# Second context product moved into the step loop, and the last batch's feed-forward tail reordered and split in halves

A Trainium2 kernel in raw Bass, reviewed for correctness before it was run.

## The reference

~~~python
import numpy as np
import jax
import jax.numpy as jnp
def _softmax(x, axis=-1):
    return jax.nn.softmax(x, axis=axis)
def _gelu(x):
    return jax.nn.gelu(x, approximate=True)
def _silu(x):
    return jax.nn.silu(x)
def _sigmoid(x):
    return jax.nn.sigmoid(x)
def _layernorm(x, axis=-1, eps=1e-05):
    m = jnp.mean(x, axis=axis, keepdims=True)
    v = jnp.var(x, axis=axis, keepdims=True)
    return (x - m) / jnp.sqrt(v + eps)
def _scatter_add(tgt, idx, src, axis=0):
    return tgt.at[idx].add(src)
def _segment_sum(src, seg, n):
    return jax.ops.segment_sum(src, seg, n)
kernel_name = 'mk_flamingo_gated_d1_seqx_r8_75d11d'
def setup_inputs(seed: int=0):
    np.random.seed(seed)
    _w = jnp.asarray
    def _rec_inputs():
        import jax
        import jax.numpy as jnp
        _rk = jax.random.key(seed)
        x = -0.0002928 + 1 * jax.random.normal(jax.random.fold_in(_rk, 1), (4, 512, 128), jnp.float32)
        _lenS = 512 - jax.random.randint(jax.random.fold_in(_rk, 7), (4,), 0, max(1, 512 // 4) + 1, jnp.int32)
        _lenS2 = 77 - jax.random.randint(jax.random.fold_in(_rk, 8), (4,), 0, max(1, 77 // 4) + 1, jnp.int32)
        _ctx_1024P = jax.random.normal(jax.random.fold_in(_rk, 11), (4, 16, 128), jnp.float32)
        _ctx_1024c = jax.random.dirichlet(jax.random.fold_in(_rk, 511), 0.3 * jnp.ones((16,), jnp.float32), (4, 77))
        _ctx_1024t = jnp.einsum('bsk,bkd->bsd', _ctx_1024c, _ctx_1024P)
        _ctx_1024t = _ctx_1024t * jax.lax.rsqrt(jnp.mean(jnp.square(_ctx_1024t)) + 1e-12) * 0.953939
        ctx_1024 = 4.13588e-05 + 0.999923 * (_ctx_1024t + 0.3 * jax.random.normal(jax.random.fold_in(_rk, 611), (4, 77, 128), jnp.float32))
        _validS = jnp.arange(512)[None, :] < _lenS[:, None]
        _validS2 = jnp.arange(77)[None, :] < _lenS2[:, None]
        _causal = jnp.tril(jnp.ones((512, 512), dtype=bool))
        mask_BxS2_bk0 = jnp.logical_not(jnp.broadcast_to(_validS2[:, :], (4, 77)))
        _g = jax.random.normal(jax.random.fold_in(_rk, 9001), (2, 1), jnp.float32)
        _g = jnp.sign(_g) * jnp.maximum(jnp.abs(_g), 1.0) + (_g == 0) * 1.0
        g_xattn = _g[0]
        g_ffn = _g[1]
        return (x, ctx_1024, mask_BxS2_bk0, g_xattn, g_ffn)
    x, ctx_1024, mask_BxS2_bk0, g_xattn, g_ffn = _rec_inputs()
    def _L0_xattn_setup():
        import jax, jax.numpy as jnp
        import numpy as np
        D_MODEL = 128
        N_HEAD = 16
        D_H = D_MODEL // N_HEAD
        key = jax.random.key(seed)
        ks = jax.random.split(key, 12)
        B, LQ, LK = (4, 128, 256)
        s = 1.0 / np.sqrt(D_MODEL)
        inp = {'q_input': jax.random.normal(ks[0], (B, LQ, D_MODEL), jnp.float32), 'kv_input': jax.random.normal(ks[1], (B, LK, D_MODEL), jnp.float32), 'key_padding_mask': jax.random.randint(ks[2], (B, LK), 0, 2) > 0, 'W_Q': jax.random.normal(ks[3], (D_MODEL, D_MODEL), jnp.float32) * s, 'b_Q': jnp.zeros((D_MODEL,), jnp.float32), 'W_K': jax.random.normal(ks[4], (D_MODEL, D_MODEL), jnp.float32) * s, 'b_K': jnp.zeros((D_MODEL,), jnp.float32), 'W_V': jax.random.normal(ks[5], (D_MODEL, D_MODEL), jnp.float32) * s, 'b_V': jnp.zeros((D_MODEL,), jnp.float32), 'W_O': jax.random.normal(ks[6], (D_MODEL, D_MODEL), jnp.float32) * s, 'b_O': jnp.zeros((D_MODEL,), jnp.float32)}
        return inp
    _L0_xattn_all = _L0_xattn_setup()
    _L0_xattn_in = {k: v for k, v in _L0_xattn_all.items() if k in ('W_Q', 'b_Q', 'W_K', 'b_K', 'W_V', 'b_V', 'W_O', 'b_O')}
    del _L0_xattn_all
    def _L0_ffn_setup():
        import jax, jax.numpy as jnp
        import numpy as np
        B, S, D = (2, 128, 128)
        E, K, F, FS = (8, 2, 64, 128)
        key = jax.random.key(seed)
        ks = jax.random.split(key, 9)
        s = lambda k, shape, fan: jax.random.normal(k, shape, jnp.float32) * fan ** (-0.5)
        return {'x': jax.random.normal(ks[0], (B, S, D), jnp.float32), 'Wr': s(ks[1], (D, E), D), 'Wg': s(ks[2], (E, D, F), D), 'Wu': s(ks[3], (E, D, F), D), 'Wd': s(ks[4], (E, F, D), F), 'Sg': s(ks[5], (D, FS), D), 'Su': s(ks[6], (D, FS), D), 'Sd': s(ks[7], (FS, D), FS), 'expert_bias': jnp.zeros((E,), jnp.float32)}
    _L0_ffn_all = _L0_ffn_setup()
    _L0_ffn_in = {k: v for k, v in _L0_ffn_all.items() if k in ('Wr', 'Wg', 'Wu', 'Wd', 'Sg', 'Su', 'Sd', 'expert_bias')}
    del _L0_ffn_all
    return {'x': x, 'ctx_1024': ctx_1024, 'mask_BxS2_bk0': mask_BxS2_bk0, 'g_xattn': g_xattn, 'g_ffn': g_ffn, 'L0_xattn_W_Q': _L0_xattn_in['W_Q'], 'L0_xattn_b_Q': _L0_xattn_in['b_Q'], 'L0_xattn_W_K': _L0_xattn_in['W_K'], 'L0_xattn_b_K': _L0_xattn_in['b_K'], 'L0_xattn_W_V': _L0_xattn_in['W_V'], 'L0_xattn_b_V': _L0_xattn_in['b_V'], 'L0_xattn_W_O': _L0_xattn_in['W_O'], 'L0_xattn_b_O': _L0_xattn_in['b_O'], 'L0_ffn_Wr': _L0_ffn_in['Wr'], 'L0_ffn_Wg': _L0_ffn_in['Wg'], 'L0_ffn_Wu': _L0_ffn_in['Wu'], 'L0_ffn_Wd': _L0_ffn_in['Wd'], 'L0_ffn_Sg': _L0_ffn_in['Sg'], 'L0_ffn_Su': _L0_ffn_in['Su'], 'L0_ffn_Sd': _L0_ffn_in['Sd'], 'L0_ffn_expert_bias': _L0_ffn_in['expert_bias']}
def reference(x, ctx_1024, mask_BxS2_bk0, g_xattn, g_ffn, L0_xattn_W_Q, L0_xattn_b_Q, L0_xattn_W_K, L0_xattn_b_K, L0_xattn_W_V, L0_xattn_b_V, L0_xattn_W_O, L0_xattn_b_O, L0_ffn_Wr, L0_ffn_Wg, L0_ffn_Wu, L0_ffn_Wd, L0_ffn_Sg, L0_ffn_Su, L0_ffn_Sd, L0_ffn_expert_bias):
    import jax
    import jax.numpy as jnp
    def _L0_xattn_ref(q_input, kv_input, key_padding_mask, W_Q, b_Q, W_K, b_K, W_V, b_V, W_O, b_O):
        import jax, jax.numpy as jnp
        import numpy as np
        D_MODEL = 128
        N_HEAD = 16
        D_H = D_MODEL // N_HEAD
        B, LQ, _ = q_input.shape
        LK = kv_input.shape[1]
        q = q_input @ W_Q + b_Q
        k = kv_input @ W_K + b_K
        v = kv_input @ W_V + b_V
        q = q.reshape(B, LQ, N_HEAD, D_H).transpose(0, 2, 1, 3)
        k = k.reshape(B, LK, N_HEAD, D_H).transpose(0, 2, 1, 3)
        v = v.reshape(B, LK, N_HEAD, D_H).transpose(0, 2, 1, 3)
        sim = jnp.einsum('bhqd,bhkd->bhqk', q, k) / jnp.sqrt(jnp.float32(D_H))
        neg_inf = jnp.finfo(sim.dtype).min
        mask = key_padding_mask[:, None, None, :]
        sim = jnp.where(mask, neg_inf, sim)
        attn = jax.nn.softmax(sim, axis=-1)
        out = jnp.einsum('bhqk,bhkd->bhqd', attn, v)
        out = out.transpose(0, 2, 1, 3).reshape(B, LQ, D_MODEL)
        return out @ W_O + b_O
    def _L0_ffn_ref(x, Wr, Wg, Wu, Wd, Sg, Su, Sd, expert_bias):
        import jax, jax.numpy as jnp
        import numpy as np
        B, S, D = (2, 128, 128)
        E, K, F, FS = (8, 2, 64, 128)
        b, s, d = x.shape
        xf = x.reshape(-1, d)
        T = xf.shape[0]
        logits = xf @ Wr + expert_bias
        top_v, top_i = jax.lax.top_k(logits, K)
        probs = jax.nn.softmax(top_v, axis=-1)
        rw = jnp.zeros_like(logits).at[jnp.arange(T)[:, None], top_i].set(probs)
        gate = jnp.einsum('td,edf->tef', xf, Wg)
        up = jnp.einsum('td,edf->tef', xf, Wu)
        h = jax.nn.silu(gate) * up
        eo = jnp.einsum('tef,efd->ted', h, Wd)
        out = jnp.einsum('te,ted->td', rw, eo)
        out = out + jax.nn.silu(xf @ Sg) * (xf @ Su) @ Sd
        return out.reshape(b, s, d)
    x = x + jnp.tanh(g_xattn[0]) * _L0_xattn_ref(_layernorm(x, axis=-1), ctx_1024, mask_BxS2_bk0, L0_xattn_W_Q, L0_xattn_b_Q, L0_xattn_W_K, L0_xattn_b_K, L0_xattn_W_V, L0_xattn_b_V, L0_xattn_W_O, L0_xattn_b_O)
    x = x + jnp.tanh(g_ffn[0]) * _L0_ffn_ref(_layernorm(x, axis=-1), L0_ffn_Wr, L0_ffn_Wg, L0_ffn_Wu, L0_ffn_Wd, L0_ffn_Sg, L0_ffn_Su, L0_ffn_Sd, L0_ffn_expert_bias)
    return x
_drawn_inputs = setup_inputs
def setup_inputs(seed=0):
    import zlib
    import numpy as np
    out = dict(_drawn_inputs(seed))
    spreads = {'L0_xattn_b_Q': (0.0, 0.1),
     'L0_xattn_b_K': (0.0, 0.1),
     'L0_xattn_b_V': (0.0, 0.1),
     'L0_xattn_b_O': (0.0, 0.1),
     'L0_ffn_expert_bias': (0.0, 0.1)}
    factors = {}
    for name, (base, spread) in spreads.items():
        noise = np.random.default_rng([zlib.crc32(name.encode()), seed]).standard_normal(out[name].shape)
        drawn = base * np.exp(spread * noise) if base else spread * noise
        out[name] = jnp.asarray(drawn.astype(out[name].dtype))
    for name, factor in factors.items():
        out[name] = (out[name] * factor).astype(out[name].dtype)
    return out
~~~

## The kernel before

This version passed the check below.

Parts that the change does not touch are left out, as marked.

~~~python
from contextlib import ExitStack
import concourse.bass as bass
from concourse import mybir
F32 = mybir.dt.float32
F32R = mybir.dt.float32r
U8 = mybir.dt.uint8
ALU = mybir.AluOpType
ACT = mybir.ActivationFunctionType
AX = mybir.AxisListType
P = 128
B = 4
S = 512
D = 128
NT = S // P
H = 16
DH = D // H
LK = 77
G = 4
HG = H // G
GR = HG * DH
TERMS = 3
KR = TERMS * GR
MR = 2 * HG
GK = HG * LK
HALF = 2 * GK
NC = 5
CH = 2 * NC
GS = 436
E = 8
FE = 64
EC = E * FE // P
FC = EC + 1
EPS = 1e-5
QB = 3
PR = 4
HR = 4
LAG = 2
CHUNKS = CH * B
FFN = FC * B
MAXIMA = G * NT
MAX_RUNS = [(MAXIMA // 2, 0, [3, 3, 2]), (0, 3, [3, 3, 4, 3, 3]), (0, 10, [3, 3, 2, 2, 2, 2, 2]), (0, 20, [3, 3, 2, 2, 2, 2, 2])]
def chunk_rows(c):
    return min(P, HALF - P * c)
def kx_parts(half, c):
# ... lines 45 to 47 left out
    if P * c + chunk_rows(c) > GK:
        parts.append((2 * half + 1, 2 * half * GS + P + P * c))
    return parts
STEP = {
    "ln1_stats": [None, None, 0, 7], "ln1_apply": [None, None, 1, 9],
    "t1": [None, None, 2, 12], "xnt": [None, None, 2, 12], "q": [None, None, 3, 13],
    "qh": [None, None, 3, 13], "ql": [None, None, 4, 14],
    "k": [None, None, 4, 14], "kx": [None, 1, 5, 15], "v": [None, 3, 6, 16], "vr": [0, 4, 7, 17],
    "split_max": [3, 8, 17, 27], "mt": [3, 8, 17, 27],
    "inverse0": [7, 17, 27, 37], "normalise0": [8, 18, 28, 38], "inverse1": [12, 22, 32, None], "normalise1": [13, 23, 33, 42],
    "project": [14, 24, 34, 44], "residual": [15, 25, 35, 45], "ln2": [17, 27, 37, 46], "t2": [18, 28, 38, 47],
    "x2h": [18, 28, 38, 47], "x2l": [19, 29, 39, 47], "logits": [20, 30, 40, 48], "sum": [21, 31, 41, 48], "pick": [21, 31, 44, 49],
    "weights": [24, 34, 47, 52], "rt": [26, 36, 49, 54],
    "indicator": [8, 18],
    "wo": [1], "bo": [3], "bias": [4],
}
KX_BESIDE = [None, 4, 1, 1]
def due(stage, step):
    return [b for b, at in enumerate(STEP[stage]) if at == step]
def max_due(step):
    pairs = []
    for b, (before, start, run) in enumerate(MAX_RUNS):
        if start <= step < start + len(run):
            done = before + sum(run[:step - start])
            pairs += [(b, n) for n in range(done, done + run[step - start])]
    return pairs[:(len(pairs) + 1) // 2], pairs[(len(pairs) + 1) // 2:]
def repeats_due(step):
    return [(b, i) for b in range(B) for i in range(3) if STEP["vr"][b] is not None and STEP["vr"][b] + i == step]
def drain_order():
    order = [("k", 0)] + [("mx", 0, n) for n in range(MAXIMA // 2)] + [("first_mt",), ("k", 1), ("v", 0)]
    for step in range(CHUNKS + FFN):
        if step >= CHUNKS:
            order.append(("up", step - CHUNKS))
        early, late = max_due(step)
        order += [("mx", b, n) for b, n in early]
        for stage in ("mt", "k", "v"):
            order += [(stage, b) for b in due(stage, step)]
        order += [("vr", b, i) for b, i in repeats_due(step)]
        order += [("rt", b) for b in due("rt", step)]
        order += [("mx", b, n) for b, n in late]
    return order
DRAIN = {use: n for n, use in enumerate(drain_order())}
CHUNK_ORDER = [FC - 1] + list(range(EC))
def build(nc, x, ctx, mask, mask_t, g_att, g_ffn, w_q, b_q, b_qx, w_k, b_k, w_v, b_v, w_o, b_o,
          w_r, w_g, w_u, w_d, s_g, s_u, s_d, e_bias, out):
    with ExitStack() as stack:
        def sb(name, shape, dt=F32):
            return stack.enter_context(nc.sbuf_tensor(name, shape, dt))
        def ps(name):
            return stack.enter_context(nc.psum_tensor(name, [P, 512], F32))
        def sem(name):
            return stack.enter_context(nc.semaphore(name))
        X = sb("X", [P, B, NT, D])
        XR = sb("XR", [P, B, NT, D])
        CTX = sb("CTX", [LK, B, D])
        MASK8 = sb("MASK8", [LK, B, LK], U8); MASKT = sb("MASKT", [LK, B], U8)
        WQ = sb("WQ", [D, D]); WK = sb("WK", [D, D]); WV = sb("WV", [D, D]); WO = sb("WO", [D, D])
        BQ = sb("BQ", [D, 1]); BV = sb("BV", [D, 1]); BO = sb("BO", [P, D])
        BK = sb("BK", [KR, G]); BQX = sb("BQX", [KR, G])
        GATES = sb("GATES", [P, 2]); TG = sb("TG", [P, 2])
        WR = sb("WR", [D, E]); EB = sb("EB", [P, E])
        WGU = sb("WGU", [D, 2, FC * P])
        WD = sb("WD", [P, FC, D])
        ID = sb("ID", [P, P])
        NEG_HALF = sb("NEG_HALF", [P, NT]); EULER = sb("EULER", [P, NT])
        RANK = sb("RANK", [P, E])
        WKX = sb("WKX", [D, G, TERMS, GR])
        WOG = sb("WOG", [D, D])
        BVB = sb("BVB", [D, P])
        BIAS = sb("BIAS", [P, D])
        SEL = sb("SEL", [LK, 3, LK], F32R)
        BD = sb("BD", [P, NC, H // 2, DH])
        MK = sb("MK", [KR, HG])
        MI = sb("MI", [P, HG])
        MIH = sb("MIH", [H, H // 2])
        SELE0 = sb("SELE0", [2 * E, E])
        SELE = sb("SELE", [2 * E, E, FE], F32R)
        WGUH = sb("WGUH", [D, 2, FC * P], F32R); WGUL = sb("WGUL", [D, 2, FC * P], F32R)
        WRX = sb("WRX", [D, 2, E], F32R)
        WDG = sb("WDG", [P, FC, D])
        INV = sb("INV", [LK, B, LK]); RV = sb("RV", [LK, B])
        NV = sb("NV", [LK, B]); NV1 = sb("NV1", [LK, B]); RNV = sb("RNV", [LK, B])
        VC = sb("VC", [LK, B]); ALLM = sb("ALLM", [LK, B]); VE = sb("VE", [LK, B])
        AI = sb("AI", [LK, B, 2, LK])
        CT = sb("CT", [D, B, 2, LK])
        ST1 = sb("ST1", [P, B, NT, 6]); MV1 = sb("MV1", [P, B, NT, 2])
        VE1 = sb("VE1", [P, B, NT]); RS1 = sb("RS1", [P, B, NT])
        XN = sb("XN", [P, 2, NT, D]); XNT = sb("XNT", [D, 2, S])
        QH = sb("QH", [D, 2, S], F32R); QL = sb("QL", [D, 2, S], F32R)
        QX = sb("QX", [KR + MR, QB, G, S], F32R)
        KF = sb("KF", [KR, 2, G, LK]); KS = sb("KS", [KR, 2, G, LK], F32R)
        KX = sb("KX", [KR + MR, QB, G * GS], F32R)
        VF = sb("VF", [LK, 2, 2, D // 2])
        VRH = sb("VRH", [LK, 2, 4, D // 2], F32R); VRL = sb("VRL", [LK, 2, 2, D // 2], F32R)
        VBD = sb("VBD", [P, QB, NC, 2, P])
        MX = sb("MX", [P, B, NT, H])
        MHL = sb("MHL", [P, B, NT, G, 2, HG], F32R)
        MT = sb("MT", [2 * H, 2, S], F32R)
        PROB = sb("PROB", [P, PR, S])
        LD = sb("LD", [P, S]); RD = sb("RD", [P, S])
        AT = sb("AT", [D, S])
# ... lines 149 to 152 left out
        WQX = PROB[:, 0, 0:TERMS * D].rearrange("p (g j r) -> p g j r", g=G, j=TERMS)
        LG = sb("LG", [P, B, NT, E]); LG2 = sb("LG2", [P, B, NT, E])
        EQ = sb("EQ", [P, B, 2, NT, E]); CA = sb("CA", [P, B, 2, NT, E]); OH = sb("OH", [P, B, 2, NT, E])
        M12 = sb("M12", [P, B, 2, NT]); RK = sb("RK", [P, B, 2, NT])
        DM = sb("DM", [P, B, NT]); EX = sb("EX", [P, B, NT]); SM = sb("SM", [P, B, NT])
        W1 = sb("W1", [P, B, NT]); W2 = sb("W2", [P, B, NT])
        RA = sb("RA", [P, B, NT, E]); RB = sb("RB", [P, B, NT, E]); RW = sb("RW", [P, B, NT, E])
        RHL = sb("RHL", [P, B, NT, 2, E], F32R)
        RWT = sb("RWT", [2 * E, B, S], F32R)
        MT0, IND = RWT[:, B - 2:B], X2L[0:H].rearrange("p b s -> p (b s)")[:, S:S + HALF]
        AR = sb("AR", [P, 2, S])
        SL, HID, OUT = XNT, PROB, XN
# ... lines 165 to 194 left out
        tanh_ready = sem("tanh_ready"); ind_ready = sem("ind_ready")
        xnt_ready = sem("xnt_ready"); qh_ready = sem("qh_ready"); kx_ready = sem("kx_ready")
        exp_ready = sem("exp_ready"); ln_ready = sem("ln_ready"); rd_ready = sem("rd_ready")
        x2h_ready = sem("x2h_ready"); silu_ready = sem("silu_ready")
        filled = sem("filled")
        t1_done = sem("t1_done"); q_done = sem("q_done"); bo_done = sem("bo_done")
        s_done = sem("s_done"); pv_done = sem("pv_done");
        o_done = sem("o_done"); t2_done = sem("t2_done"); lg_done = sem("lg_done");
        gate_done = sem("gate_done"); rw_done = sem("rw_done"); y_chunk = sem("y_chunk"); y_done = sem("y_done")
        PREP_MK, PREP_MI, PREP_MIH, PREP_SELE0, PREP_SEL, PREP_SELE, PREP_AI, PREP_AI2, PREP_WO, PREP_BVB = range(1, 11)
        CONST_ID, CONST_PAD, CONST_BD, CONST_RANK = 1, 2, 4, 5
        Q0_BANK = [sring[0], sring[1], acc[0], acc[1]]
        block = stack.enter_context(nc.Block())
        def tok(ap, b):
            return ap.rearrange("b (p t) d -> b p t d", t=NT)[b]
        def col(ap):
            return ap.rearrange("(p o) -> p o", o=1)
        def on_all(ap, n):
            return ap.rearrange("(o k) -> o k", o=1).to_broadcast([n, ap.shape[0]])
        @block.sync
        def _(sp):
            sp.dma_start(X[:, 0], tok(x, 0)).then_inc(d_x[0], 16)
            sp.dma_start(MASK8[:], mask.rearrange("(o b) k -> o b k", o=1).to_broadcast([LK, B, LK])).then_inc(d_mask, 16)
            sp.dma_start(MASKT[:], mask_t).then_inc(d_mask, 16)
            sp.dma_start(CTX[:], ctx.rearrange("b k d -> k b d")).then_inc(d_ctx, 16)
            sp.dma_start(X[:, 1], tok(x, 1)).then_inc(d_x[1], 16)
            sp.dma_start(WV[:], w_v).then_inc(d_wv, 16)
            sp.dma_start(BQ[:], col(b_q)).then_inc(d_bq1, 16)
            sp.dma_start(X[:, 2], tok(x, 2)).then_inc(d_x[2], 16)
            sp.dma_start(X[:, 3], tok(x, 3)).then_inc(d_x[3], 16)
            def send_q(b):
                if b >= QB:
                    sp.wait_ge(s_done, CH * (b - QB + 1))
                sp.wait_ge(qh_ready, b)
                for term, src in enumerate((QH, QH, QL)):
                    if src is QL:
                        sp.wait_ge(ql_ready, b)
                    for g in range(G):
                        rows = slice(GR * g, GR * g + GR)
                        sp.dma_start(QX[GR * term:GR * term + GR, b % QB, g, :].bitcast(F32),
                                     src[rows, b % 2, :].bitcast(F32)).then_inc(d_q[b], 16)
            def send_max(b):
                if b >= QB:
                    sp.wait_ge(s_done, CH * (b - QB + 1))
                sp.wait_ge(drained, DRAIN[("mt", b)] + 1)
                for g in range(G):
                    sp.dma_start(QX[KR:KR + MR, b % QB, g, :].bitcast(F32),
                                 MT[MR * g:MR * g + MR, b % 2, :].bitcast(F32)).then_inc(d_m[b], 16)
            sp.dma_start(WGU[:, 0, 0:EC * P].rearrange("d (e f) -> d e f", e=E), w_g.rearrange("e d f -> d e f")).then_inc(d_ffn, 16)
            sp.dma_start(WGU[:, 1, 0:EC * P].rearrange("d (e f) -> d e f", e=E), w_u.rearrange("e d f -> d e f")).then_inc(d_ffn, 16)
            sp.dma_start(WGU[:, 0, EC * P:], s_g).then_inc(d_ffn, 16)
            sp.dma_start(WGU[:, 1, EC * P:], s_u).then_inc(d_ffn, 16)
            sp.dma_start(WD[:, 0:EC, :], w_d.rearrange("(c e) f d -> (e f) c d", c=EC)).then_inc(d_ffn, 16)
            sp.dma_start(WD[:, EC, :], s_d).then_inc(d_ffn, 16)
            sp.dma_start(WR[:], w_r).then_inc(d_ffn, 16)
            send_q(1)
            for now in range(CHUNKS):
                for b in due("q", now):
                    send_q(b)
                for b in due("mt", now):
                    if b > 0:
                        send_max(b)
            for b in range(B):
                sp.wait_ge(out_ready, b + 1)
                sp.dma_start(tok(out, b), OUT[:, b % 2]).then_inc(d_out[b], 16)
            for b in range(B):
                sp.wait_ge(d_out[b], 16)
        @block.gpsimd
        def _(pool):
            steps = [0]
            def step(ins):
                steps[0] += 1
                ins.then_inc(pool_step, 1)
                pool.wait_ge(pool_step, steps[0])
            step(pool.memset(ID[:], 0.0))
            pool.affine_select(out=ID[:], in_=ID[:], compare_op=ALU.not_equal, fill=1.0, base=0,
# ... lines 271 to 300 left out
            def residual_bias(b):
                pool.wait_ge(d_x[b], 16)
                pool.wait_ge(bias_ready, 1)
                pool.tensor_tensor(XR[:, b], X[:, b], BIAS[:].unsqueeze(1).to_broadcast([P, NT, D]), ALU.add).then_inc(xb_ready, 1)
            pool.wait_ge(d_ffn, 16 * 7)
            pool.tensor_copy(WGUH[:], WGU[:]).then_inc(wffn_ready, 1)
# ... lines 307 to 310 left out
            pool.wait_ge(tanh_ready, 1)
            pool.tensor_scalar(WDG[:], WD[:], TG[:, 1:2], None, ALU.mult).then_inc(wffn_ready, 1)
            pool.wait_ge(var1_ready, 3)
            rstd(MV1, VE1, RS1, 2, rs1_ready)
# ... lines 315 to 328 left out
        def _(act):
# ... lines 330 to 343 left out
                    act.wait_ge(q0_done, G)
                if b == 3:
                    act.wait_ge(q_done, 1)
                act.activation(XNT[:, b % 2], pre[:], ACT.Copy).then_inc(xnt_ready, 1)
            def qh(b):
                act.wait_ge(q_done, b)
                if b >= 3:
                    act.wait_ge(d_q[b - 2], 16 * TERMS * G)
                act.activation(QH[:, b % 2], pre[:], ACT.Identity, bias=BQ[:]).then_inc(qh_ready, 1)
            def first_context(pair):
                act.wait_ge(ct_done, pair + 1)
                act.activation(CT[:, 2 * pair:2 * pair + 2].rearrange("p b a k -> p (b a k)"), post[:, 0:4 * LK], ACT.Copy).then_inc(ct_ready, 1)
            def first_queries(g):
                act.wait_ge(q0_done, g + 1)
                act.activation(QX[0:KR, 0, g], Q0_BANK[g][0:KR, :], ACT.Identity, bias=BQX[:, g:g + 1]).then_inc(q0h_ready, 1)
            def indicator(s):
                act.activation(KX[KR:KR + MR, s].rearrange("p (g c) -> p g c", g=G)[:, :, 0:GK]
                               .rearrange("p g (h k) -> p g h k", h=HG),
                               MI[KR:KR + MR, :].unsqueeze(1).unsqueeze(3).to_broadcast([MR, G, HG, LK]),
# ... lines 363 to 382 left out
                if n >= 2:
                    act.wait_ge(at_ready, n - 1)
                act.activation(RD[num], LD[num], ACT.Exp, scale=-1.0).then_inc(rd_ready, 1)
            def x2h(b):
                act.wait_ge(t2_done, b + 1)
                act.activation(X2H[:, b], post[:], ACT.Copy).then_inc(x2h_ready, 1)
            xnt(0)
            act.wait_ge(d_bq, 48)
            first_queries(0)
            first_context(0)
            first_queries(1)
            xnt(1)
            kx(0)
            act.wait_ge(d_bq1, 16)
            qh(1)
            first_queries(2)
            first_queries(3)
            act.wait_ge(prep, PREP_MIH)
            act.activation(IND.rearrange("p (h k) -> p h k", k=LK), MIH[:].unsqueeze(2).to_broadcast([H, H // 2, LK]), ACT.Copy).then_inc(ind_ready, 1)
            indicator(1)
            first_context(1)
            act.wait_ge(d_gate, 32)
            act.activation(TG[:], GATES[:], ACT.Tanh).then_inc(tanh_ready, 1)
            nc.scalar.preload_act_table_set("natural_log_exp_and_others")
            def silu(n):
                act.wait_ge(gate_done, n + 1)
                if n >= 2:
                    act.wait_ge(drained, DRAIN[("up", n - 2)] + 1)
                act.activation(SL[:, n % 2], sring[n % 2][:], ACT.Silu).then_inc(silu_ready, 1)
            for now in range(CHUNKS + FFN):
                if now < CHUNKS:
                    exp(now)
                else:
                    silu(now - CHUNKS)
                for half in range(2):
                    for b in due(f"inverse{half}", now):
                        inverse(b, half)
                for b in due("xnt", now):
                    xnt(b)
                for b in due("qh", now):
                    qh(b)
                for b in range(1, B):
                    if 0 <= now - STEP["kx"][b] < HG // KX_BESIDE[b]:
                        first = KX_BESIDE[b] * (now - STEP["kx"][b])
                        kx(b, range(first, first + KX_BESIDE[b]))
                for i in due("indicator", now):
                    indicator((i + 2) % QB)
# ... lines 430 to 432 left out
        def _(v):
# ... lines 434 to 454 left out
            def ln1_apply(b):
# ... lines 456 to 458 left out
                for t in range(NT):
                    v.tensor_scalar(XN[:, b % 2, t], X[:, b, t], MV1[:, b, t, 0:1], RS1[:, b, t:t + 1],
                                    ALU.subtract, ALU.mult).then_inc(xn_ready, 1)
            def ql(b):
                v.wait_ge(q_done, b)
                v.wait_ge(qh_ready, b)
                if b >= 3:
                    v.wait_ge(d_q[b - 2], 16 * TERMS * G)
                v.scalar_tensor_tensor(QL[:, b % 2], pre[:], BQ[:], QH[:, b % 2].bitcast(F32), ALU.add, ALU.subtract).then_inc(ql_ready, 1)
            def first_queries(g):
                lo = slice(2 * GR, KR)
                v.wait_ge(q0h_ready, g + 1)
                v.scalar_tensor_tensor(QX[lo, 0, g], Q0_BANK[g][lo, :], BQX[lo, g:g + 1], QX[lo, 0, g].bitcast(F32),
                                       ALU.add, ALU.subtract).then_inc(q0l_ready, 1)
            def full(use):
                v.wait_ge(filled, DRAIN[use] + 1)
                return dring[DRAIN[use] % 2]
            def keys_k(b):
                bank = full(("k", b))
                v.tensor_tensor(KF[:, b % 2], bank[0:KR, 0:GK].rearrange("p (g k) -> p g k", g=G),
                                BK[:].unsqueeze(2).to_broadcast([KR, G, LK]), ALU.add).then_inc(drained, 1)
                v.wait_ge(drained, DRAIN[("k", b)] + 1)
                if b >= 2:
                    v.wait_ge(kx_ready, HG * (b - 1))
# ... lines 483 to 485 left out
            def keys_v(b):
                bank = full(("v", b))
                v.tensor_scalar(VF[:, b % 2], bank[0:LK, 0:D].rearrange("p (a c) -> p a c", a=2), VE[:, b:b + 1], None, ALU.mult).then_inc(drained, 1)
                v.wait_ge(drained, DRAIN[("v", b)] + 1)
                if b >= 2:
                    v.wait_ge(filled, DRAIN[("vr", b - 2, 2)] + 1)
                mark(v.tensor_copy(VRH[:, b % 2, 0:4:3], VF[:, b % 2]))
                step(v.tensor_copy(VRH[:, b % 2, 1:3], VE[:, b:b + 1].unsqueeze(2).to_broadcast([LK, 2, D // 2])))
                v.tensor_tensor(VRL[:, b % 2], VF[:, b % 2], VRH[:, b % 2, 0:4:3].bitcast(F32), ALU.subtract).then_inc(vr_ready, 1)
            def keys_vr(b, i):
# ... lines 496 to 499 left out
                v.tensor_tensor(VBD[:, b % QB, first:last].rearrange("p c a (t n) -> p c (a t) n", t=2),
                                bank[:, 0:(last - first) * 2 * P].rearrange("p (c q n) -> p c q n", q=4, n=P // 2),
                                BD[:, first:last].rearrange("p c h d -> p c (h d)").unsqueeze(2).to_broadcast([P, last - first, 4, P // 2]),
                                ALU.mult).then_inc(drained, 1)
            def maximum(b, n):
                bank = full(("mx", b, n))
                g, t = n // NT, n % NT
                v.tensor_reduce(MX[:, b, t, HG * g:HG * g + HG], bank[:, 0:GK].rearrange("p (h k) -> p h k", k=LK), AX.X, ALU.max).then_inc(drained, 1)
            def split_max(b):
                v.wait_ge(drained, DRAIN[("mx", b, MAXIMA - 1)] + 1)
                mx = MX[:, b].rearrange("p t (g r) -> p (t g) r", g=G)
                hl = MHL[:, b].rearrange("p t g m r -> p (t g) m r")
                step(v.tensor_scalar(hl[:, :, 0, :], mx, -1.0, None, ALU.mult))
                v.scalar_tensor_tensor(hl[:, :, 1, :], mx, -1.0, hl[:, :, 0, :].bitcast(F32), ALU.mult, ALU.subtract).then_inc(mhl_ready, 1)
            def split_first_max(half):
                v.wait_ge(drained, DRAIN[("mx", 0, MAXIMA // 2 * (half + 1) - 1)] + 1)
                groups = range(G // 2 * half, G // 2 * (half + 1))
                for g in groups:
                    m = mark(v.tensor_scalar(MHL[:, 0, :, g, 0], MX[:, 0, :, HG * g:HG * g + HG], -1.0, None, ALU.mult))
                v.wait_ge(dve, m)
                for g in groups:
                    v.scalar_tensor_tensor(MHL[:, 0, :, g, 1], MX[:, 0, :, HG * g:HG * g + HG], -1.0, MHL[:, 0, :, g, 0].bitcast(F32),
                                           ALU.mult, ALU.subtract).then_inc(mhl_ready, 1)
            def first_max_rows(half):
                bank = full(("mt", 0) if half else ("first_mt",))
                v.tensor_copy(MT0[:, half], bank[0:H, :]).then_inc(drained, 1)
            def max_rows(b):
                bank = full(("mt", b))
                if b == 3:
                    v.wait_ge(d_m[1], 16 * G)
                v.tensor_copy(MT[:, b % 2], bank[0:2 * H, :]).then_inc(drained, 1)
            def normalise(b, half):
                n = 2 * b + half
# ... lines 533 to 539 left out
                if b >= 1:
                    v.wait_ge(o_done, b)
                v.tensor_tensor(AT[num], acc[n % 2][num, :], RD[num], ALU.mult).then_inc(at_ready, 1)
            def residual(b):
                v.wait_ge(o_done, b + 1)
                v.wait_ge(xb_ready, b + 1)
                v.tensor_tensor(XR[:, b].rearrange("p t d -> p (t d)"), post[:], XR[:, b].rearrange("p t d -> p (t d)"), ALU.add).then_inc(x1_ready, 1)
                v.wait_ge(x1_ready, b + 1)
                stats(XR, ST2, MV2, b, var2_ready)
            def ln2_apply(b):
# ... lines 550 to 552 left out
                for t in range(NT):
                    v.tensor_scalar(XN2[:, t], XR[:, b, t], MV2[:, b, t, 0:1], RS2[:, b, t:t + 1],
                                    ALU.subtract, ALU.mult).then_inc(xn2_ready, 1)
            def x2l(b):
                v.wait_ge(x2h_ready, b + 1)
# ... lines 558 to 568 left out
            def logit_sum(b):
                v.wait_ge(lg_done, b + 1)
                v.tensor_reduce(LG2[:, b], post[:, 0:NT * 2 * E].rearrange("p (t m e) -> p t e m", t=NT, m=2), AX.X, ALU.add).then_inc(lg_ready, 1)
            def route_pick(b):
                v.wait_ge(lg_ready, b + 1)
# ... lines 574 to 579 left out
            def route_weights(b):
# ... lines 581 to 588 left out
                v.tensor_tensor(RHL[:, b, :, 1], RW[:, b], RHL[:, b, :, 0].bitcast(F32), ALU.subtract).then_inc(rhl_ready, 1)
            def finish_rows(b):
                v.wait_ge(y_done, b + 1)
                if b >= 2:
                    v.wait_ge(d_out[b - 2], 16)
                bank = y_bank[b % 2]
                v.tensor_tensor(OUT[:, b % 2].rearrange("p t d -> p (t d)"), bank[:], XR[:, b].rearrange("p t d -> p (t d)"), ALU.add).then_inc(out_ready, 1)
            v.wait_ge(const_ready, CONST_ID)
            v.tensor_reduce(MK[:], ID[0:KR, 0:KR].rearrange("p (j h d) -> p h j d", j=TERMS, h=HG), AX.XY, ALU.add).then_inc(prep, 1)
            v.tensor_reduce(MI[KR:KR + MR], ID[KR:KR + MR, KR:KR + MR].rearrange("p (j h) -> p h j", h=HG), AX.X, ALU.add).then_inc(prep, 1)
            v.tensor_reduce(MIH[:].rearrange("p (g h) -> p g h", h=HG), ID[0:H, 0:H].rearrange("p (g j h) -> p g h j", h=HG, j=2), AX.X, ALU.add).then_inc(prep, 1)
            v.tensor_reduce(SELE0[:], ID[0:2 * E, 0:2 * E].rearrange("p (j e) -> p e j", j=2), AX.X, ALU.add).then_inc(prep, 1)
            v.tensor_copy(SEL[:], ID[0:LK, 0:LK].unsqueeze(1).to_broadcast([LK, 3, LK])).then_inc(prep, 1)
            v.wait_ge(prep, PREP_SELE0)
            v.tensor_copy(SELE[:], SELE0[:].unsqueeze(2).to_broadcast([2 * E, E, FE])).then_inc(prep, 1)
            ln1_stats(0)
            v.wait_ge(d_mask, 32)
# ... lines 606 to 616 left out
            def mixing(b0, b1):
# ... lines 618 to 620 left out
                for b in range(b0, b1):
                    last = v.scalar_tensor_tensor(AI[:, b, 0], INV[:, b], RV[:, b:b + 1], AI[:, b, 0], ALU.mult, ALU.add)
                    if b < b1 - 1:
                        mark(last)
                last.then_inc(prep, 1)
            mixing(0, 2)
            ln1_stats(1)
# ... lines 628 to 637 left out
                    ql(1)
            split_first_max(0)
            first_queries(2)
            first_max_rows(0)
            first_queries(3)
            keys_k(1)
            keys_v(0)
            v.wait_ge(const_ready, CONST_BD)
            def hidden(n):
                c, b = CHUNK_ORDER[n % FC], n // FC
                bank = full(("up", n))
                if n < HR:
                    v.wait_ge(pv_done, CHUNKS - HR + n + 1)
                elif (n - HR) % FC < FC - 1:
                    v.wait_ge(y_chunk, (n - HR) - (n - HR) // FC + 1)
                else:
                    v.wait_ge(y_done, (n - HR) // FC + 1)
                v.wait_ge(silu_ready, n + 1)
                if c == FC - 1:
                    v.tensor_tensor(HID[:, n % HR], SL[:, n % 2], bank[:], ALU.mult).then_inc(drained, 1)
                else:
                    v.wait_ge(rw_done, EC * b + c + 1)
                    v.tensor_tensor(AR[:, n % 2], SL[:, n % 2], rw_bank[:], ALU.mult).then_inc(ar_ready, 1)
                    v.wait_ge(ar_ready, EC * b + c + 1)
                    v.tensor_tensor(HID[:, n % HR], AR[:, n % 2], bank[:], ALU.mult).then_inc(drained, 1)
            for now in range(CHUNKS + FFN):
                if now >= CHUNKS:
                    hidden(now - CHUNKS)
# ... lines 666 to 678 left out
                for _ in due("wo", now):
                    v.wait_ge(tanh_ready, 1)
                    v.wait_ge(d_att, 64)
                    v.tensor_scalar(WOG[:], WO[:], TG[:, 0:1], None, ALU.mult).then_inc(prep, 1)
                    v.tensor_copy(BVB[:], BV[:].to_broadcast([D, P])).then_inc(prep, 1)
                for _ in due("bias", now):
                    v.wait_ge(bo_done, 1)
                    v.scalar_tensor_tensor(BIAS[:], BO[:], TG[:, 0:1], post[:, 0:D], ALU.mult, ALU.add).then_inc(bias_ready, 1)
                for b in due("mt", now):
                    if b == 0:
# ... lines 689 to 710 left out
                    route_pick(b)
                for b in due("weights", now):
                    route_weights(b)
                for b in due("rt", now):
                    v.tensor_copy(RWT[:, b], full(("rt", b))[0:2 * E, :]).then_inc(drained, 1)
                for b, n in late:
                    maximum(b, n)
                if now > CHUNKS + FC and (now - CHUNKS) % FC == LAG:
                    finish_rows((now - CHUNKS) // FC - 1)
            finish_rows(B - 1)
        @block.tensor
        def _(pe):
            def drained_bank(use):
                n = DRAIN[use]
                if n >= 2:
                    pe.wait_ge(drained, n - 1)
                return dring[n % 2]
            def t1(b):
                pe.wait_ge(xn_ready, NT * (b + 1))
# ... lines 730 to 737 left out
            def q(b):
                pe.wait_ge(xnt_ready, b + 1)
                pe.matmul(pre[:], WQ[:], XNT[:, b % 2], start=True, stop=True).then_inc(q_done, 1)
            def context(pair):
                if pair > 0:
                    pe.wait_ge(ct_ready, pair)
                for b in (2 * pair, 2 * pair + 1):
                    at = 2 * LK * (b - 2 * pair)
# ... lines 746 to 793 left out
            def scores(n):
# ... lines 795 to 804 left out
                if b == 0:
                    if c == 0:
                        pe.wait_ge(drained, DRAIN[("mt", 0) if half else ("first_mt",)] + 1)
                    last = pe.matmul(sring[n % 2][0:rows, :], IND[:, P * c:P * c + rows], MT0[:, half], start=False, stop=True)
                last.then_inc(s_done, 1)
# ... lines 810 to 819 left out
            def project(b):
                pe.wait_ge(at_ready, 2 * b + 2)
                pe.wait_ge(*((lg_ready, b) if b >= 1 else (bias_ready, 1)))
                for t in range(NT):
                    last = pe.matmul(post[:, D * t:D * t + D], AT[:, P * t:P * t + P], WOG[:], start=True, stop=True)
# ... lines 825 to 843 left out
                for t in range(NT):
                    last = pe.transpose(bank[0:2 * E, P * t:P * t + P], RHL[:, b, t].rearrange("p m e -> p (m e)").bitcast(F32), ID[:])
                last.then_inc(filled, 1)
            def split_product(bank, w, c, b, done):
                at = slice(P * c, P * c + P)
                for k, (wt, xt) in enumerate(((WGUH, X2H), (WGUH, X2L), (WGUL, X2H))):
                    last = pe.matmul(bank[:], wt[:, w, at], xt[:, b], start=(k == 0), stop=(k == 2))
                last.then_inc(done, 1)
            def gate_up(n):
                b, c = n // FC, CHUNK_ORDER[n % FC]
                if n < 2:
                    pe.wait_ge(exp_ready, CH * B - 1 + n)
                else:
                    pe.wait_ge(silu_ready, n - 1)
                split_product(sring[n % 2], 0, c, b, gate_done)
                split_product(drained_bank(("up", n)), 1, c, b, filled)
                if c < EC:
                    m = EC * b + c
                    if m >= 1:
                        pe.wait_ge(ar_ready, m)
                    else:
                        pe.wait_ge(at_ready, 2 * B - 1)
                    pe.wait_ge(drained, DRAIN[("rt", b)] + 1)
                    pe.matmul(rw_bank[:], SELE[:, 2 * c:2 * c + 2].rearrange("p e f -> p (e f)"), RWT[:, b], start=True, stop=True).then_inc(rw_done, 1)
            def down(n):
                b, k = n // FC, n % FC
                c = CHUNK_ORDER[k]
                bank = y_bank[b % 2]
                pe.wait_ge(drained, DRAIN[("up", n)] + 1)
                if k == 0 and b == 0:
                    pe.wait_ge(wffn_ready, 5)
                if k == 0 and b == 1:
                    pe.wait_ge(at_ready, 2 * B)
                if k == 0 and b >= 2:
                    pe.wait_ge(out_ready, b - 1)
                for t in range(NT):
                    last = pe.matmul(bank[:, D * t:D * t + D], HID[:, n % HR, P * t:P * t + P], WDG[:, c],
                                     start=(k == 0 and t == 0), stop=(k == FC - 1 and t == NT - 1), skip_group_check=True)
                last.then_inc(y_done if k == FC - 1 else y_chunk, 1)
            pe.wait_ge(const_ready, CONST_ID)
            t1(0)
            pe.wait_ge(wqx_ready, 1)
            pe.wait_ge(xnt_ready, 1)
            first_queries(0)
            pe.wait_ge(d_ctx, 16)
            pe.wait_ge(prep, PREP_AI)
            context(0)
            first_queries(1)
            pe.wait_ge(wqx_ready, 2)
            keys_k(0)
            t1(1)
            first_queries(2)
            q(1)
            first_queries(3)
            pe.wait_ge(kx_ready, HG)
            for n in range(MAXIMA // 2):
                maximum(0, n)
            pe.wait_ge(prep, PREP_AI2)
            context(1)
            first_max_rows(0)
            keys_k(1)
            pe.wait_ge(d_wv, 16)
            keys_v(0)
            pe.wait_ge(const_ready, CONST_PAD)
            for now in range(CHUNKS + FFN + LAG):
                if now < CHUNKS:
                    if now % CH == 0:
                        pe.wait_ge(ind_ready, now // CH + 1)
                        if now > 0:
                            pe.wait_ge(d_m[now // CH], 16 * G)
                    scores(now)
                elif now < CHUNKS + FFN:
                    if now == CHUNKS:
                        pe.wait_ge(wffn_ready, 4)
                    gate_up(now - CHUNKS)
                early, late = max_due(now) if now < CHUNKS else ([], [])
                for b, n in early:
                    maximum(b, n)
                for b in due("t1", now):
                    t1(b)
                for b in due("q", now):
                    q(b)
                for _ in due("bo", now):
                    pe.wait_ge(prep, PREP_BVB)
                    pe.wait_ge(ct_ready, 2)
                    pe.matmul(post[:, 0:D], BVB[:], WOG[:], start=True, stop=True).then_inc(bo_done, 1)
                for b in due("project", now):
                    project(b)
                for b in due("t2", now):
                    t2(b)
                for b in due("mt", now):
                    if b == 0:
                        first_max_rows(1)
                    else:
                        max_rows(b)
                for b in due("k", now):
# ... lines 940 to 954 left out
def kernel(**inputs):
# ... lines 956 to 964 left out
    for name in names:
# ... lines 966 to 973 left out
        for i, a in enumerate(views):
            arrays[f"in{i}_{name}"] = a
            args.append(nc.dram_tensor(f"in{i}_{name}", a.shape, mybir.dt.from_np(a.dtype), kind="ExternalInput").ap())
    result = nc.dram_tensor("out_0", (B, S, D), F32, kind="ExternalOutput").ap()
# ... lines 978 to 980 left out
~~~

## The change

The change shortens the head and tail of the schedule. The second pair's context product and its evacuation move from the preamble to step 1, so the first scores start sooner. For the last batch the shared expert becomes the final feed-forward chunk, so it needs no routing weights. Its hidden product, down projection, residual add and store then run in two halves of two token tiles each, so evacuation and store of the first half overlap the matmuls of the second.

~~~diff
--- before.py
+++ after.py
@@ -58,8 +58,9 @@
     "project": [14, 24, 34, 44], "residual": [15, 25, 35, 45], "ln2": [17, 27, 37, 46], "t2": [18, 28, 38, 47],
     "x2h": [18, 28, 38, 47], "x2l": [19, 29, 39, 47], "logits": [20, 30, 40, 48], "sum": [21, 31, 41, 48], "pick": [21, 31, 44, 49],
     "weights": [24, 34, 47, 52], "rt": [26, 36, 49, 54],
     "indicator": [8, 18],
+    "context": [1], "context_rows": [1],
     "wo": [1], "bo": [3], "bias": [4],
 }
 KX_BESIDE = [None, 4, 1, 1]
 def due(stage, step):
@@ -86,9 +87,11 @@
         order += [("rt", b) for b in due("rt", step)]
         order += [("mx", b, n) for b, n in late]
     return order
 DRAIN = {use: n for n, use in enumerate(drain_order())}
-CHUNK_ORDER = [FC - 1] + list(range(EC))
+def ffn_chunk(n):
+    b, k = n // FC, n % FC
+    return b, (k - 1) % FC if b < B - 1 else k
 def build(nc, x, ctx, mask, mask_t, g_att, g_ffn, w_q, b_q, b_qx, w_k, b_k, w_v, b_v, w_o, b_o,
           w_r, w_g, w_u, w_d, s_g, s_u, s_d, e_bias, out):
     with ExitStack() as stack:
         def sb(name, shape, dt=F32):
@@ -200,8 +203,9 @@
         t1_done = sem("t1_done"); q_done = sem("q_done"); bo_done = sem("bo_done")
         s_done = sem("s_done"); pv_done = sem("pv_done");
         o_done = sem("o_done"); t2_done = sem("t2_done"); lg_done = sem("lg_done");
         gate_done = sem("gate_done"); rw_done = sem("rw_done"); y_chunk = sem("y_chunk"); y_done = sem("y_done")
+        last_hidden = sem("last_hidden")
         PREP_MK, PREP_MI, PREP_MIH, PREP_SELE0, PREP_SEL, PREP_SELE, PREP_AI, PREP_AI2, PREP_WO, PREP_BVB = range(1, 11)
         CONST_ID, CONST_PAD, CONST_BD, CONST_RANK = 1, 2, 4, 5
         Q0_BANK = [sring[0], sring[1], acc[0], acc[1]]
         block = stack.enter_context(nc.Block())
@@ -253,13 +257,17 @@
                     send_q(b)
                 for b in due("mt", now):
                     if b > 0:
                         send_max(b)
-            for b in range(B):
+            for b in range(B - 1):
                 sp.wait_ge(out_ready, b + 1)
                 sp.dma_start(tok(out, b), OUT[:, b % 2]).then_inc(d_out[b], 16)
+            for half in range(2):
+                tiles = slice(NT // 2 * half, NT // 2 * (half + 1))
+                sp.wait_ge(out_ready, B + half)
+                sp.dma_start(tok(out, B - 1)[:, tiles], OUT[:, (B - 1) % 2, tiles]).then_inc(d_out[B - 1], 16)
             for b in range(B):
-                sp.wait_ge(d_out[b], 16)
+                sp.wait_ge(d_out[b], 32 if b == B - 1 else 16)
         @block.gpsimd
         def _(pool):
             steps = [0]
             def step(ins):
@@ -349,9 +357,9 @@
                 act.wait_ge(q_done, b)
                 if b >= 3:
                     act.wait_ge(d_q[b - 2], 16 * TERMS * G)
                 act.activation(QH[:, b % 2], pre[:], ACT.Identity, bias=BQ[:]).then_inc(qh_ready, 1)
-            def first_context(pair):
+            def context_rows(pair):
                 act.wait_ge(ct_done, pair + 1)
                 act.activation(CT[:, 2 * pair:2 * pair + 2].rearrange("p b a k -> p (b a k)"), post[:, 0:4 * LK], ACT.Copy).then_inc(ct_ready, 1)
             def first_queries(g):
                 act.wait_ge(q0_done, g + 1)
@@ -388,9 +396,9 @@
                 act.activation(X2H[:, b], post[:], ACT.Copy).then_inc(x2h_ready, 1)
             xnt(0)
             act.wait_ge(d_bq, 48)
             first_queries(0)
-            first_context(0)
+            context_rows(0)
             first_queries(1)
             xnt(1)
             kx(0)
             act.wait_ge(d_bq1, 16)
@@ -399,9 +407,8 @@
             first_queries(3)
             act.wait_ge(prep, PREP_MIH)
             act.activation(IND.rearrange("p (h k) -> p h k", k=LK), MIH[:].unsqueeze(2).to_broadcast([H, H // 2, LK]), ACT.Copy).then_inc(ind_ready, 1)
             indicator(1)
-            first_context(1)
             act.wait_ge(d_gate, 32)
             act.activation(TG[:], GATES[:], ACT.Tanh).then_inc(tanh_ready, 1)
             nc.scalar.preload_act_table_set("natural_log_exp_and_others")
             def silu(n):
@@ -416,8 +423,10 @@
                     silu(now - CHUNKS)
                 for half in range(2):
                     for b in due(f"inverse{half}", now):
                         inverse(b, half)
+                for _ in due("context_rows", now):
+                    context_rows(1)
                 for b in due("xnt", now):
                     xnt(b)
                 for b in due("qh", now):
                     qh(b)
@@ -643,18 +652,21 @@
             keys_k(1)
             keys_v(0)
             v.wait_ge(const_ready, CONST_BD)
             def hidden(n):
-                c, b = CHUNK_ORDER[n % FC], n // FC
+                b, c = ffn_chunk(n)
                 bank = full(("up", n))
                 if n < HR:
                     v.wait_ge(pv_done, CHUNKS - HR + n + 1)
                 elif (n - HR) % FC < FC - 1:
                     v.wait_ge(y_chunk, (n - HR) - (n - HR) // FC + 1)
                 else:
                     v.wait_ge(y_done, (n - HR) // FC + 1)
                 v.wait_ge(silu_ready, n + 1)
-                if c == FC - 1:
+                if n == FFN - 1:
+                    for at in (slice(0, S // 2), slice(S // 2, S)):
+                        v.tensor_tensor(HID[:, n % HR, at], SL[:, n % 2, at], bank[:, at], ALU.mult).then_inc(last_hidden, 1)
+                elif c == FC - 1:
                     v.tensor_tensor(HID[:, n % HR], SL[:, n % 2], bank[:], ALU.mult).then_inc(drained, 1)
                 else:
                     v.wait_ge(rw_done, EC * b + c + 1)
                     v.tensor_tensor(AR[:, n % 2], SL[:, n % 2], rw_bank[:], ALU.mult).then_inc(ar_ready, 1)
@@ -716,9 +728,14 @@
                 for b, n in late:
                     maximum(b, n)
                 if now > CHUNKS + FC and (now - CHUNKS) % FC == LAG:
                     finish_rows((now - CHUNKS) // FC - 1)
-            finish_rows(B - 1)
+            v.wait_ge(d_out[B - 3], 16)
+            for half in range(2):
+                v.wait_ge(y_done, B + half)
+                tiles = slice(NT // 2 * half, NT // 2 * (half + 1))
+                v.tensor_tensor(OUT[:, (B - 1) % 2, tiles], y_bank[(B - 1) % 2][:].rearrange("p (t d) -> p t d", t=NT)[:, tiles],
+                                XR[:, B - 1, tiles], ALU.add).then_inc(out_ready, 1)
         @block.tensor
         def _(pe):
             def drained_bank(use):
                 n = DRAIN[use]
@@ -849,9 +866,9 @@
                 for k, (wt, xt) in enumerate(((WGUH, X2H), (WGUH, X2L), (WGUL, X2H))):
                     last = pe.matmul(bank[:], wt[:, w, at], xt[:, b], start=(k == 0), stop=(k == 2))
                 last.then_inc(done, 1)
             def gate_up(n):
-                b, c = n // FC, CHUNK_ORDER[n % FC]
+                b, c = ffn_chunk(n)
                 if n < 2:
                     pe.wait_ge(exp_ready, CH * B - 1 + n)
                 else:
                     pe.wait_ge(silu_ready, n - 1)
@@ -866,20 +883,25 @@
                     pe.wait_ge(drained, DRAIN[("rt", b)] + 1)
                     pe.matmul(rw_bank[:], SELE[:, 2 * c:2 * c + 2].rearrange("p e f -> p (e f)"), RWT[:, b], start=True, stop=True).then_inc(rw_done, 1)
             def down(n):
                 b, k = n // FC, n % FC
-                c = CHUNK_ORDER[k]
+                b, c = ffn_chunk(n)
                 bank = y_bank[b % 2]
-                pe.wait_ge(drained, DRAIN[("up", n)] + 1)
+                if n < FFN - 1:
+                    pe.wait_ge(drained, DRAIN[("up", n)] + 1)
                 if k == 0 and b == 0:
                     pe.wait_ge(wffn_ready, 5)
                 if k == 0 and b == 1:
                     pe.wait_ge(at_ready, 2 * B)
                 if k == 0 and b >= 2:
                     pe.wait_ge(out_ready, b - 1)
                 for t in range(NT):
+                    if n == FFN - 1 and t % (NT // 2) == 0:
+                        pe.wait_ge(last_hidden, t // (NT // 2) + 1)
                     last = pe.matmul(bank[:, D * t:D * t + D], HID[:, n % HR, P * t:P * t + P], WDG[:, c],
                                      start=(k == 0 and t == 0), stop=(k == FC - 1 and t == NT - 1), skip_group_check=True)
+                    if n == FFN - 1 and t == NT // 2 - 1:
+                        last.then_inc(y_done, 1)
                 last.then_inc(y_done if k == FC - 1 else y_chunk, 1)
             pe.wait_ge(const_ready, CONST_ID)
             t1(0)
             pe.wait_ge(wqx_ready, 1)
@@ -897,10 +919,8 @@
             first_queries(3)
             pe.wait_ge(kx_ready, HG)
             for n in range(MAXIMA // 2):
                 maximum(0, n)
-            pe.wait_ge(prep, PREP_AI2)
-            context(1)
             first_max_rows(0)
             keys_k(1)
             pe.wait_ge(d_wv, 16)
             keys_v(0)
@@ -922,8 +942,11 @@
                 for b in due("t1", now):
                     t1(b)
                 for b in due("q", now):
                     q(b)
+                for _ in due("context", now):
+                    pe.wait_ge(prep, PREP_AI2)
+                    context(1)
                 for _ in due("bo", now):
                     pe.wait_ge(prep, PREP_BVB)
                     pe.wait_ge(ct_ready, 2)
                     pe.matmul(post[:, 0:D], BVB[:], WOG[:], start=True, stop=True).then_inc(bo_done, 1)
~~~

## The check

The check is the build for the chip, then a run in the instruction-level simulator with its race detector on. The run must end, and the outputs must be finite and agree with the reference within bounds. The ways it can end:

A. it passes
B. a data race: two accesses to the same memory (SBUF, PSUM or DRAM) that nothing orders, a PSUM bank conflict among them
C. a semaphore race: a wait that different increments can meet, or an increment or clear that is not ordered with a wait and can change what the wait sees
D. deadlock or hang: instructions wait on each other for ever, whether the build finds the cycle, the simulator stops, or the run times out
E. NaN or inf turns up in an output or on the way
F. wrong values: finite, but they differ from the reference by more than the check allows
G. a read of memory that was never written or still holds another tile's data, or an access out of bounds
H. the build refuses the kernel: no space, an operand or instruction that the hardware rules do not allow, or a check of the builder such as low-precision accumulation
I. the chip stops the program with an error

## The review, before the run

**Last `y_bank`, split in halves (highest risk).** For b = 3 the bank is `y_bank[1]`, one 2 KiB PSUM bank. `down(19)` issues tiles t = 0 and 1 into columns 0–255, and t = 1 does `last.then_inc(y_done, 1)`. It then waits only on `last_hidden >= 2` and writes t = 2 and 3 into columns 256–511 of the same bank, on all 128 partitions.

The vector engine issues both hidden halves first, then passes `v.wait_ge(y_done, B + half)` at 4 and reads columns 0–255. Nothing makes the tensor engine's t = 2, 3 wait for that read, and the read does not wait for them. `last_hidden` reaches 2 before the read, so it gives no order.

The two accesses also overlap in time. The second hidden half takes roughly 0.4 µs, about as long as t = 0 and 1, so t = 2 starts just as the read does.

The bytes are disjoint, but the Trainium skill's PSUM page says a tensor-engine write and a vector read of one bank and quadrant collide even at disjoint columns, and that PSUM must be guarded by bank. The old `finish_rows(B - 1)` waited for the whole bank. No other visible place lets one engine read a bank while the tensor engine still writes it.

**Counts of `y_done`.** Batches 0–2 give 3 and the last batch gives two more. The waits are 4 and 5. `hidden` waits on 1, 2 and 3 only. Safe.

**`last_hidden` and `drained`.** `last_hidden` gets two increments and is awaited at 1 and 2. Use `("up", 19)` no longer increments `drained`. It is the last use in the order, `silu(19)` asks only for `up` 17, and `down(19)` skips the wait. Safe.

**HID slot.** n = 19 uses slot 3, last read by `down(15)`. The wait is `y_chunk >= 15 - 3 + 1 = 13`, and `down(15)` is the 13th increment. The second half's write and the first half's matmul reads touch different columns of HID. Safe.

**Chunk order.** For b < 3, `(k - 1) % FC` gives 4, 0, 1, 2, 3 as before. For b = 3 it gives 0–4. The routing matmul with m = 12 now comes at n = 15, step 55. `rt` of batch 3 is copied at step 54, and `pe.wait_ge(drained, DRAIN[("rt", b)] + 1)` guards it. `ar_ready >= 12` comes from `hidden(14)`. `rw_done` counts 13–16 match. There is no cycle.

**Accumulation.** Start is still at k = 0, t = 0, and the later tiles overwrite onto cleared bits. The first half is read before the stop flag, but a synchronised partial read is allowed and the group check is skipped.

**Output.** `OUT[:, 1]` waits on `d_out[1]`. `out_ready` reaches 4 and 5 for the two stores. `d_out[3]` collects 32 and the final wait asks for 32. The slices of `tok(out, B - 1)` keep the layout.

**Context move.** `post` is free from `context(0)`, guarded by `ct_ready >= 1`, until `bo` at step 3, which waits on `ct_ready >= 2`. The evacuation at step 1 follows `exp(1)`, whose scores precede the context matmuls. The early maxima use keys already made. `PREP_AI2` still guards `AI`. Batch 1's keys need only the first pair, and batch 2's start at step 4. No deadlock or stale read was found.

**Numerics and legality.** Only the order of accumulation for batch 3 changes. Every new vector instruction has one PSUM input. One semaphore is added.

The least trust goes to the concurrent use of `y_bank[1]`. It passes only if the detector compares bytes rather than banks.

A 0.28, B 0.62, C 0.02, D 0.03, E 0.005, F 0.015, G 0.01, H 0.01, I 0.01

Forecast: B.

## The result

The version failed with a data race.

~~~text
PsumBankConflict: PSUM bank conflict (core 0): DVE READ(acc1) and the earlier PE WRITE(acc1) both use PSUM bank 5, partitions 0-31, and nothing orders them: the earlier instruction is PE instruction #566 and engine DVE is only synchronized with PE instructions through #564. Two engines may not access one 2048-byte PSUM bank within the same 32-partition quadrant at the same time, reads included and whether or not their bytes overlap (here partitions 0-127 on PE and 0-127 on DVE): the bank is one single-ported RAM per partition and the hardware does not arbitrate. On trn2 the NEFF runs to completion and NRT reports TRAINIUM_NC_ERROR_TYPE_PSUM_COLLISION (NRT_EXEC_COMPLETED_WITH_ERR, code 1004), a colliding read can return corrupted data and a colliding Activation or DVE write is mostly dropped; measured for every pairing of a PE write, an Activation read or write and a DVE read or write in one block, clean across quadrants and across banks. Order the two with a semaphore wait, or put them on different banks. (neuron-cc's scheduler fences such pairs, in a pass concourse does not run; Tile serializes the accesses to each PSUM bank.)
Prior Instruction I-2266 :  PE Matmult out=[dt.float32@acc1_set+384:[[512, 128], [1, 128]]] in=[dt.float32@WDG_set+512:[[640, 128], [1, 128]], dt.float32@PROB_set+1920:[[2048, 128], [1, 128]]] start_tensor_calc=False stop_tensor_calc=True tile_size=(128, 128) tile_position=(0, 0)  update:S[y_done]++1
Current Instruction I-1337 : DVE TensorTensor wait:S[y_done]>=4 out=[dt.float32@XN_set+512:[[1024, 128], [1, 256]]] in=[dt.float32@acc1_set:[[512, 128], [1, 256]], dt.float32@XR_set+1536:[[2048, 128], [1, 256]]] op=AluOpType.add  update:S[out_ready]++1
~~~

## The repair

A later version passed the same check. Against the failing version:

~~~diff
--- before.py
+++ after.py
@@ -727,19 +727,19 @@
                     v.tensor_copy(RWT[:, b], full(("rt", b))[0:2 * E, :]).then_inc(drained, 1)
                 for b, n in late:
                     maximum(b, n)
                 if now > CHUNKS + FC and (now - CHUNKS) % FC == LAG:
                     finish_rows((now - CHUNKS) // FC - 1)
             v.wait_ge(d_out[B - 3], 16)
             for half in range(2):
                 v.wait_ge(y_done, B + half)
                 tiles = slice(NT // 2 * half, NT // 2 * (half + 1))
-                v.tensor_tensor(OUT[:, (B - 1) % 2, tiles], y_bank[(B - 1) % 2][:].rearrange("p (t d) -> p t d", t=NT)[:, tiles],
+                v.tensor_tensor(OUT[:, (B - 1) % 2, tiles], (y_bank[(B - 1) % 2], post)[half][:].rearrange("p (t d) -> p t d", t=NT)[:, tiles],
                                 XR[:, B - 1, tiles], ALU.add).then_inc(out_ready, 1)
         @block.tensor
         def _(pe):
             def drained_bank(use):
                 n = DRAIN[use]
                 if n >= 2:
                     pe.wait_ge(drained, n - 1)
                 return dring[n % 2]
             def t1(b):
@@ -886,25 +886,30 @@
                 b, k = n // FC, n % FC
                 b, c = ffn_chunk(n)
                 bank = y_bank[b % 2]
                 if n < FFN - 1:
                     pe.wait_ge(drained, DRAIN[("up", n)] + 1)
                 if k == 0 and b == 0:
                     pe.wait_ge(wffn_ready, 5)
                 if k == 0 and b == 1:
                     pe.wait_ge(at_ready, 2 * B)
+                if k == 0 and b == B - 1:
+                    pe.wait_ge(lg_ready, B)
+                first, final = ((0,), (NT - 1,)) if b < B - 1 else ((0, NT // 2), (NT // 2 - 1, NT - 1))
                 if k == 0 and b >= 2:
                     pe.wait_ge(out_ready, b - 1)
                 for t in range(NT):
                     if n == FFN - 1 and t % (NT // 2) == 0:
                         pe.wait_ge(last_hidden, t // (NT // 2) + 1)
+                    if b == B - 1 and t == NT // 2:
+                        bank = post
                     last = pe.matmul(bank[:, D * t:D * t + D], HID[:, n % HR, P * t:P * t + P], WDG[:, c],
-                                     start=(k == 0 and t == 0), stop=(k == FC - 1 and t == NT - 1), skip_group_check=True)
+                                     start=(k == 0 and t in first), stop=(k == FC - 1 and t in final), skip_group_check=True)
                     if n == FFN - 1 and t == NT // 2 - 1:
                         last.then_inc(y_done, 1)
                 last.then_inc(y_done if k == FC - 1 else y_chunk, 1)
             pe.wait_ge(const_ready, CONST_ID)
             t1(0)
             pe.wait_ge(wqx_ready, 1)
             pe.wait_ge(xnt_ready, 1)
             first_queries(0)
             pe.wait_ge(d_ctx, 16)
~~~

## Which parts matter

Each of these was run through the same check:

- only the part of the repair at lines 736 to 736 (from `v.tensor_tensor(OUT[:, (B - 1) % 2, tiles], y_bank[(B - 1) % 2][:].rea`) of the failing version: failed with a data race, as before
- only the part of the repair at lines 895 to 895 (from `if k == 0 and b >= 2:`) of the failing version: failed with a data race, as before
- the repair without its part at lines 736 to 736 (from `v.tensor_tensor(OUT[:, (B - 1) % 2, tiles], y_bank[(B - 1) % 2][:].rea`) of the failing version: gave wrong values ("output 0 (4, 512, 128): relative error 2.720e-01 (under 2e-2 is asked for); farthest at (3, 247, 66): -2.2183849811553955 for 2.0629723072052")
- the repair without its part at lines 900 to 901 (from `last = pe.matmul(bank[:, D * t:D * t + D], HID[:, n % HR, P * t:P * t `) of the failing version: failed with a data race, as before

## Why

**The fault.** `down(19)` writes all four token tiles of batch 3 into one PSUM bank, `y_bank[1]`, which the tool names `acc1`, bank 5. After tile t = 1 the change posts an early increment:

`if n == FFN - 1 and t == NT // 2 - 1:` / `last.then_inc(y_done, 1)`

The tensor engine then goes on to t = 2 and t = 3 in columns 256–511 of that bank. Its only further wait is `pe.wait_ge(last_hidden, t // (NT // 2) + 1)`, at 2.

The vector engine runs both halves of `hidden(19)`, which bring `last_hidden` to 2, and only then reaches `v.wait_ge(y_done, B + half)`. Batches 0–2 leave `y_done` at 3 and t = 1 makes it 4, so half 0 may read columns 0–255 from then on. Nothing orders that read with t = 2 or t = 3 in either direction.

**How the message fits.** The prior matmul writes `acc1_set+384`, and 384 = 3·128, so t = 3. It reads `WDG_set+512`, chunk 4, and `PROB_set+1920` = 3·512 + 384, hidden slot 3. Of the chunks that end a batch (n = 4, 9, 14, 19), only 19 uses slot 3.

The current instruction waits for `y_done` at 4 and reads 256 columns of `acc1_set`, which is half 0. The tool says that DVE is synchronized only through PE #564 while the write is #566. That agrees with t = 1, 2, 3 being #564, #565, #566. The columns are disjoint, but the rule goes by bank and quadrant, as the message states.

**The repair.** For batch 3, in every chunk, tiles 2 and 3 now go to another bank through `if b == B - 1 and t == NT // 2:` / `bank = post`. Half 1 reads that bank through `(y_bank[(B - 1) % 2], post)[half][:]`. While the vector engine reads `acc1`, the tensor engine writes `post`. This is a cure: the overlap of halves stays and the shared bank is gone.

The runs of parts agree:

- Without the matmul part (lines 900–901) the race remains, because every tile still goes to `acc1`.
- The changed read alone (line 736) also leaves the race, since half 0 still reads the bank that t = 2 and t = 3 write.
- The repair without the changed read gives wrong values and no race report. Row 247 of batch 3 is p = 61, t = 3, in the second half. That half was then read from columns of `acc1` that batch 3's down projection never wrote. They probably still held batch 1's result; no run shows their content.
- The part at line 895 alone, with the `lg_ready` wait and the `first, final` tuples, leaves the race. The matmul line needs the tuples by name.

`start` at t = 2 opens the accumulation in the new bank, which the start at t = 0 in `acc1` does not cover. Whether values would be wrong without it was not run.

The wait `pe.wait_ge(lg_ready, B)` guards reuse of `post` after `logit_sum(3)`. The visible code seems to order this already. `route_pick(3)` waits for `lg_ready` on the vector engine at step 49, before `hidden(15)` at step 55, whose `drained` increment `down(15)` awaits. Omitting the wait was not run.

**Unrelated.** The context move, `ffn_chunk`, the split of `hidden(19)`, the two stores and the `d_out` counts all stay as they are in the version that passed.

**Not settled.** Why the tool named t = 3 and not t = 2 is not shown. Neither is how far the read and the writes overlap in time.

## On a chip

It can do harm on a chip: the Trainium skill's page "PSUM — Partial Sum Buffer" reports that a tensor-engine write and a vector read of one bank and quadrant at the same time end with status 1004, disjoint columns included, and that a colliding read mostly returns wrong data. The code leaves the timing open, so a collision is possible; no run on a chip shows how often the two would actually meet here.

## The review in hindsight

The review was right and named the exact pair. The deciding step was "Nothing makes the tensor engine's t = 2, 3 wait for that read, and the read does not wait for them", together with the observation that `last_hidden` reaches 2 before the read and so gives no order. It then applied the rule by bank and not by byte, which the tool's text confirms.

One supporting step was weak: "about as long as t = 0 and 1, so t = 2 starts just as the read does". The time of an fp32 matmul was assumed there and not worked out. The forecast did not need it, because the tool reports the missing order by instruction counts (#564 against #566), not by a measured overlap.

## What to carry to other kernels

When a PSUM result is split so that one half is evacuated while the other is still being computed, give each half its own bank; disjoint columns of one bank are not enough. For every semaphore increment posted partway through a series of matmuls, list the later matmuls that write the same bank and find the wait that orders them with the reader. When a half moves to another bank, move its reader as well, open the accumulation there, and check that the earlier readers of that bank are done before the first write: here, in the run without the changed read, the moved writes removed the race report and the old read, left behind, gave wrong values.
